# A change to a kernel

A Trainium2 kernel in Tile for eight cores. Each change is traced through the code before it is run; then its result is given, and at the end why.

## The kernel

This version passes the check below.

~~~python
import numpy as np
import concourse.bass as bass
from concourse import mybir
from concourse.masks import make_identity
from concourse.replica_groups import get_cc_xor_peer_info
AF = mybir.ActivationFunctionType
ALU = mybir.AluOpType
BF = mybir.dt.bfloat16
F16 = mybir.dt.float16
F32 = mybir.dt.float32
PSUM = bass.MemoryType.PSUM
P = 128
ALL = ("core_a", "core_b", "hbm")
TWO_PI = float(2 * np.pi)
MAGIC = 12582912.0
SAFE = 70.0
def input_shard_spec():
    return {
        "x": (ALL, None, None),
        "ctx_1024": (ALL, None, None),
        "fside_BxSx2_0": (ALL, None, None),
    }
def _consts():
    p = np.arange(P)
    j = p % 16
    t = np.zeros((P, 16), np.float32)
    t[:, 0] = 10000.0 ** (-((j % 8) // 2) / 4.0)
    t[:, 1] = np.where(p % 2 == 0, -1.0, 1.0)
    t[:, 2] = ((p // 16) % 2 == 0).astype(np.float32)
    t[:, 3] = ((p // 16) % 2 == 1).astype(np.float32)
    t[:, 4] = -0.5
    t[p, 8 + p // 16] = 1.0
    return t
def _onehot():
    t = np.zeros((16, 16, P), np.float16)
    for e in range(16):
        t[e, e, :] = 1.0
    return t.reshape(16, 16 * P)
def kernel(tc, ins, outs):
    nc = tc.nc
    te, ve, se, ge, sp = nc.tensor, nc.vector, nc.scalar, nc.gpsimd, nc.sync
    ET = mybir.EngineType
    with (
        tc.tile_pool(name="w", bufs=1) as w,
        tc.tile_pool(name="wk2", bufs=2) as wk2,
        tc.tile_pool(name="wk3", bufs=3) as wk3,
        tc.tile_pool(name="hp", bufs=8) as hp,
        tc.tile_pool(name="hq", bufs=4) as hq,
        tc.tile_pool(name="ew", bufs=11) as ewp,
        tc.tile_pool(name="t2", bufs=11) as t2p,
        tc.tile_pool(name="b8", bufs=3) as b8p,
        tc.tile_pool(name="ps", bufs=2, space=PSUM) as ps,
    ):
        def ew(shape):
            return ewp.tile(shape, BF, name="ew", tag="ew")
        def t2(shape, dt):
            return t2p.tile(shape, dt, name="t2", tag="t2")
        def b8(shape, dt):
            return b8p.tile(shape, dt, name="b8", tag="b8")
        def psA(shape, dt=F32):
            return ps.tile(shape, dt, name="A", tag="A", bufs=2)
        def psB(shape, dt=F32):
            return ps.tile(shape, dt, name="B", tag="B", bufs=4)
        pos = w.tile([P, 2, 2], BF, name="pos")
        se.dma_start(out=pos[:], in_=ins["fside_BxSx2_0"][0].rearrange("(t p) a -> p t a", p=P))
        cst = w.tile([P, 16], F32, name="cst")
        se.dma_start(out=cst[:], in_=nc.inline_tensor(_consts(), name="cst_tab")[:, :])
        xT = t2([P, 4, 256], BF)
        sp.dma_start_transpose(out=xT[:], in_=ins["x"][0])
        brow = w.tile([1, 1536], BF, name="brow")
        se.dma_start(out=brow[:, 0:512], in_=ins["L0_attn_bk"][:].unsqueeze(0))
        se.dma_start(out=brow[:, 512:1024], in_=ins["L0_attn_bv"][:].unsqueeze(0))
        se.dma_start(out=brow[:, 1024:1536], in_=ins["L0_xattn_bout"][:].unsqueeze(0))
        bqn = w.tile([16, 128], BF, name="bqn")
        se.dma_start(out=bqn[:], in_=ins["L0_attn_bq"][:].rearrange("(h d) -> h d", h=16))
        wkvT = ew([P, 2, 4, 512])
        sp.dma_start_transpose(out=wkvT[:, 0], in_=ins["L0_attn_Wk"][:, :])
        sp.dma_start_transpose(out=wkvT[:, 1], in_=ins["L0_attn_Wv"][:, :])
        wqT = [ew([P, 2, 4, 512]) for i in range(2)]
        for i in range(4):
            sp.dma_start_transpose(out=wqT[i // 2][:, i % 2], in_=ins["L0_attn_Wq"][i * 512:(i + 1) * 512, :])
        woT = [ew([P, 8, 512]) for i in range(2)]
        for i in range(4):
            sp.dma_start_transpose(out=woT[i // 2][:, (i % 2) * 4:(i % 2) * 4 + 4, :], in_=ins["L0_attn_Wo"][:, i * 512:(i + 1) * 512])
        ctxT = w.tile([P, 2, 256], BF, name="ctxT")
        sp.dma_start_transpose(out=ctxT[:], in_=ins["ctx_1024"][0])
        wx = ew([P, 4096])
        wkv = wx[:, 0:2048].rearrange("p (a f) -> p a f", a=2)
        sp.dma_start(out=wkv, in_=ins["L0_xattn_Wkv"][:, :].rearrange("(a p) f -> p a f", p=P))
        xwq = wx[:, 2048:4096].rearrange("p (a f) -> p a f", a=4)
        sp.dma_start(out=xwq, in_=ins["L0_xattn_Wq"][:, :].rearrange("(a p) f -> p a f", p=P))
        wy = ew([P, 4096])
        wout = wy[:, 0:2048].rearrange("p (a f) -> p a f", a=4)
        sp.dma_start(out=wout, in_=ins["L0_xattn_Wout"][:, :].rearrange("(a p) f -> p a f", p=P))
        xwS = wy[:, 2048:4096].rearrange("p (a f) -> p a f", a=4)
        gwT = w.tile([P, 4, 16], BF, name="gwT")
        sp.dma_start_transpose(out=gwT[:], in_=ins["L0_ffn_gate_w"][:, :])
        ebias = w.tile([P, 16], BF, name="ebias")
        sp.dma_start(out=ebias[:], in_=ins["L0_ffn_expert_bias"][:].unsqueeze(0).to_broadcast([P, 16]))
        oh = w.tile([16, 16, P], F16, name="oh")
        sp.dma_start(out=oh[:].rearrange("p a b -> p (a b)"), in_=nc.inline_tensor(_onehot(), name="oh_tab")[:, :])
        swg = w.tile([P, 4, 256], BF, name="swg")
        swu = w.tile([P, 4, 256], BF, name="swu")
        swd = w.tile([P, 2, 512], BF, name="swd")
        sp.dma_start_transpose(out=swg[:], in_=ins["L0_ffn_sw_gate"][:, :])
        sp.dma_start_transpose(out=swu[:], in_=ins["L0_ffn_sw_up"][:, :])
        sp.dma_start_transpose(out=swd[:], in_=ins["L0_ffn_sw_down"][:, :])
        wz = w.tile([P, 512], BF, name="wz")
        ve.memset(wz[:], 0.0)
        idb = w.tile([P, P], BF, name="idb")
        make_identity(nc, idb[:])
        idh = w.tile([P, P], F16, name="idh")
        ge.tensor_copy(idh[:], idb[:])
        ones = w.tile([1, 256], BF, name="ones")
        ve.memset(ones[:], 1.0)
        on128 = w.tile([P, P], BF, name="on128")
        ve.memset(on128[:], 1.0)
        va = w.tile([P, 2, 4, 129], F16, name="va")
        ge.memset(va[:, :, :, 128:129], 1.0)
        vx = w.tile([P, 2, 32, 17], F16, name="vx")
        ge.memset(vx[:, :, :, 16:17], 1.0)
        def ln_stats(src):
            st = wk3.tile([P, 6], F32, name="st")
            ve.bn_stats(st[:], src)
            mv = wk3.tile([P, 2], F32, name="mv")
            ve.bn_aggr(mv[:], st[:])
            rs = wk3.tile([P, 1], F32, name="rs")
            ve.tensor_scalar(rs[:], mv[:, 1:2], 1e-5, None, op0=ALU.add)
            ge.tensor_tensor(rs[:], rs[:], cst[:, 4:5], op=ALU.pow)
            return mv, rs
        def ln_hilo(src, hi, lo, act=False, stats=None, mid=None):
            mv, rs = stats or ln_stats(src)
            if mid:
                mid()
            xf = wk2.tile([P, 512], F32, name="xf", tag="xf")
            if act:
                nm = wk3.tile([P, 1], F32, name="nm")
                ve.scalar_tensor_tensor(nm[:], mv[:, 0:1], -1.0, rs[:], op0=ALU.mult, op1=ALU.mult)
                ve.tensor_scalar(hi, src, mv[:, 0:1], rs[:], op0=ALU.subtract, op1=ALU.mult)
                se.activation(xf[:], src, AF.Identity, scale=rs[:], bias=nm[:])
            else:
                ve.tensor_scalar(hi, src, mv[:, 0:1], rs[:], op0=ALU.subtract, op1=ALU.mult)
                ve.tensor_scalar(xf[:], src, mv[:, 0:1], rs[:], op0=ALU.subtract, op1=ALU.mult)
            ge.tensor_tensor(lo, xf[:], hi, op=ALU.subtract)
        def heat(n, pool=None):
            hot = (pool or psA)([P, 512])
            for i in range(n):
                te.matmul(hot[:], lhsT=wz[:, 0:P], rhs=wz[:], start=True, stop=True)
        def transpose_to(dst, src, t, pool=None):
            tp = (pool or psB)([P, 4, P], F16)
            for k in range(4):
                te.transpose(tp[:, k, :], src[:, t, k * P:(k + 1) * P], idh[:])
            ve.tensor_copy(dst[:, :, t * P:(t + 1) * P], tp[:])
        region = tc.manual_schedule(engines={ET.PE, ET.Activation, ET.DVE, ET.Pool})
        region.__enter__()
        warm = psB([P, 512])
        for i in range(9):
            te.matmul(warm[:], lhsT=wz[:, 0:P], rhs=wz[:], start=True, stop=True)
        prep = w.tile([P, 2, 8, 2, 8], BF, name="prep")
        for t in range(2):
            for a in range(2):
                ge.tensor_copy(prep[:, t, :, a, :], pos[:, t, a:a + 1].unsqueeze(2).to_broadcast([P, 8, 8]))
        pp = psB([P, 2, P], BF)
        for t in range(2):
            te.transpose(pp[:, t, :], prep[:, t].rearrange("p a b c -> p (a b c)"), idb[:])
        ang = t2([P, 2, 256], F32)
        ve.tensor_scalar(ang[:, 0, :], pp[:].rearrange("p a b -> p (a b)"), cst[:, 0:1], float(np.pi / 2), op0=ALU.mult, op1=ALU.add)
        ve.tensor_scalar(ang[:, 1, :], pp[:].rearrange("p a b -> p (a b)"), cst[:, 0:1], None, op0=ALU.mult)
        nrev = t2([P, 2, 256], F32)
        ve.tensor_scalar(nrev[:], ang[:], 1.0 / TWO_PI, MAGIC, op0=ALU.mult, op1=ALU.add)
        ve.tensor_scalar(nrev[:], nrev[:], -MAGIC, None, op0=ALU.add)
        ve.scalar_tensor_tensor(ang[:], nrev[:], -TWO_PI, ang[:], op0=ALU.mult, op1=ALU.add)
        lim = float(np.float32(3.1415925))
        ve.tensor_scalar(ang[:], ang[:], lim, -lim, op0=ALU.min, op1=ALU.max)
        CS = w.tile([P, 2, 256], F32, name="CS")
        se.activation(CS[:], ang[:], AF.Sin)
        ge.tensor_scalar(CS[:, 1, :], CS[:, 1, :], cst[:, 1:2], 0.0, op0=ALU.mult, op1=ALU.add)
        bqp = psB([P, 16], BF)
        te.transpose(bqp[:], bqn[:], idb[0:16, 0:16])
        nbq = w.tile([P, 16], F32, name="nbq")
        bq1 = w.tile([P, 16], F32, name="bq1")
        ve.tensor_scalar(nbq[:], bqp[:], -1.0, None, op0=ALU.mult)
        ve.tensor_scalar(bq1[:], bqp[:], 1.0, None, op0=ALU.add)
        sk = t2([P, 2, 512], BF)
        for t in range(2):
            kp = psB([P, 512])
            te.matmul(kp[:], lhsT=ones[:, 0:128], rhs=brow[:, 0:512], start=True, stop=False)
            for k in range(4):
                te.matmul(kp[:], lhsT=xT[:, k, t * P:(t + 1) * P], rhs=wkvT[:, 0, k, :], start=False, stop=k == 3)
            m_ = hq.tile([P, 512], BF, name="hq", tag="hq")
            se.activation(m_[:], kp[:], AF.Relu, scale=-1.0)
            e_ = hq.tile([P, 512], BF, name="hq", tag="hq")
            se.activation(e_[:], m_[:], AF.Exp, scale=-1.0)
            ve.scalar_tensor_tensor(sk[:, t, :], kp[:], 1.0, e_[:], op0=ALU.add, op1=ALU.max)
        for t in range(2):
            vp = psB([P, 512])
            te.matmul(vp[:], lhsT=ones[:, 0:128], rhs=brow[:, 512:1024], start=True, stop=False)
            for k in range(4):
                te.matmul(vp[:], lhsT=xT[:, k, t * P:(t + 1) * P], rhs=wkvT[:, 1, k, :], start=False, stop=k == 3)
            ve.tensor_copy(va[:, t, :, 0:128], vp[:].rearrange("p (g e) -> p g e", g=4))
        sq = b8([P, 16, 256], BF)
        aT = b8([P, 16, 256], F16)
        kv = w.tile([P, 4, 129], BF, name="kv")
        ats = {}
        qst = {}
        def q_mm(i):
            qp = psA([P, 4, 256])
            e_ = wk2.tile([P, 4, 256], BF, name="qe")
            m_ = wk2.tile([P, 4, 256], BF, name="qm")
            for f in range(4):
                for k in range(4):
                    te.matmul(qp[:, f, :], lhsT=wqT[i // 2][:, i % 2, k, f * P:(f + 1) * P], rhs=xT[:, k, :], start=k == 0, stop=k == 3)
            for f in range(4):
                h = i * 4 + f
                se.activation(m_[:, f, :], qp[:, f, :], AF.Relu, scale=-1.0, bias=nbq[:, h:h + 1])
            for f in (0, 2):
                se.activation(e_[:, f:f + 2, :], m_[:, f:f + 2, :], AF.Exp, scale=-1.0)
            qst[i] = (qp, e_)
        def q_fin(i):
            qp, e_ = qst[i]
            for f in range(4):
                h = i * 4 + f
                ve.scalar_tensor_tensor(sq[:, h, :], qp[:, f, :], bq1[:, h:h + 1], e_[:, f, :], op0=ALU.add, op1=ALU.max)
        def kv_all():
            for g in range(4):
                kvp = psB([P, 129])
                for t in range(2):
                    te.matmul(kvp[:], lhsT=sk[:, t, g * P:(g + 1) * P], rhs=va[:, t, g, :], start=t == 0, stop=t == 1)
                ve.tensor_copy(kv[:, g, :], kvp[:])
        def attn_mm(i):
            np_ = psB([P, 2, 4])
            for t in range(2):
                for j in range(4):
                    te.matmul(np_[:, t, j:j + 1], lhsT=sq[:, 4 * i + j, t * P:(t + 1) * P], rhs=kv[:, i, 128:129], start=True, stop=True)
            rec = wk2.tile([P, 2, 4, 1], F32, name="rec")
            ve.tensor_scalar(rec[:, :, :, 0], np_[:], 1e-6, None, op0=ALU.add)
            ve.reciprocal(rec[:], rec[:])
            for t in range(2):
                ap_ = psB([P, 4, P])
                for j in range(4):
                    te.matmul(ap_[:, j, :], lhsT=sq[:, 4 * i + j, t * P:(t + 1) * P], rhs=kv[:, i, 0:128], start=True, stop=True)
                at = hp.tile([P, 4, P], F16, name="h", tag="h")
                ve.tensor_tensor(at[:], ap_[:], rec[:, t].to_broadcast([P, 4, P]), op=ALU.mult)
                ats[i, t] = at
        def attn_tr(i):
            for t in range(2):
                tp = psB([P, 4, P], F16)
                for j in range(4):
                    te.transpose(tp[:, j, :], ats[i, t][:, j, :], idh[:])
                dst = aT[:, 4 * i:4 * i + 4, t * P:(t + 1) * P]
                if t == 0:
                    ve.tensor_copy(dst, tp[:])
                else:
                    se.copy(dst, tp[:])
        wkS = t2([P, 2, 512], BF)
        def swap(dst, src):
            v0 = src.rearrange("p a (f two) -> p a f two", two=2)
            v1 = dst.rearrange("p a (f two) -> p a f two", two=2)
            ge.tensor_copy(v1[:, :, :, 0], v0[:, :, :, 1])
            ge.tensor_copy(v1[:, :, :, 1], v0[:, :, :, 0])
        kM = [w.tile([P, 4, 256], F16, name=f"kM{o}") for o in range(2)]
        kr = t2([P, 4, 256], F16)
        def ctx_k(c):
            rp = psB([P, 2, 256])
            for s, l_ in enumerate((wkv, wkS)):
                for k in range(2):
                    te.matmul(rp[:, s, :], lhsT=l_[:, k, c * P:(c + 1) * P], rhs=ctxT[:, k, :], start=k == 0, stop=k == 1)
            t12 = wk3.tile([P, 2, 256], F16, name="t12")
            ve.tensor_tensor(t12[:], rp[:], CS[:], op=ALU.mult)
            ve.tensor_tensor(kr[:, c, :], t12[:, 0, :], t12[:, 1, :], op=ALU.add)
        kb = w.tile([P, 4, 8], F16, name="kb")
        def k_mask():
            for o in range(2):
                ve.tensor_scalar(kM[o][:], kr[:], cst[:, 2 + o:3 + o], None, op0=ALU.mult)
        kmx = w.tile([P, 4], F32, name="kmx")
        def k_max(i):
            ve.tensor_reduce(kmx[:, 2 * i:2 * i + 2], kr[:, 2 * i:2 * i + 2, :], axis=mybir.AxisListType.X, op=ALU.max, apply_absolute_value=True)
        def k_bound():
            ve.tensor_tensor(kb[:], cst[:, 8:16].unsqueeze(1).to_broadcast([P, 4, 8]), kmx[:].unsqueeze(2).to_broadcast([P, 4, 8]), op=ALU.mult)
        def ctx_v(t):
            vp = psB([P, 512])
            for k in range(2):
                te.matmul(vp[:], lhsT=ctxT[:, k, t * P:(t + 1) * P], rhs=wkv[:, k, 512:1024], start=k == 0, stop=k == 1)
            se.copy(vx[:, t, :, 0:16], vp[:].rearrange("p (h d) -> p h d", d=16))
        wo_ps = {}
        def wo(t, i):
            if i == 0:
                wo_ps[t] = psB([P, 512])
                for k in range(4):
                    te.matmul(wo_ps[t][:, k * P:(k + 1) * P], lhsT=xT[:, k, t * P:(t + 1) * P], rhs=idb[:], start=k == 0, stop=False)
            for h in range(4 * i, 4 * i + 4):
                te.matmul(wo_ps[t][:], lhsT=aT[:, h, t * P:(t + 1) * P], rhs=woT[h // 8][:, h % 8, :], start=False, stop=h == 15)
        x1h = t2([P, 2, 512], F16)
        x1l = t2([P, 2, 512], F16)
        x1T = t2([P, 4, 256], F16)
        q_mm(0)
        kv_all()
        q_fin(0)
        q_mm(1)
        attn_mm(0)
        q_fin(1)
        q_mm(2)
        attn_tr(0)
        q_mm(3)
        attn_mm(1)
        q_fin(2)
        wo(0, 0)
        attn_tr(1)
        attn_mm(2)
        swap(wkS[:], wkv[:, :, 0:512])
        swap(xwS, xwq)
        q_fin(3)
        wo(0, 1)
        ctx_v(0)
        attn_tr(2)
        ctx_v(1)
        attn_mm(3)
        wo(0, 2)
        ctx_k(0)
        attn_tr(3)
        ctx_k(1)
        ctx_k(2)
        ctx_k(3)
        k_mask()
        wo(0, 3)
        ln_hilo(wo_ps[0][:], x1h[:, 0, :], x1l[:, 0, :], act=True, mid=lambda: k_max(0))
        wo(1, 0)
        wo(1, 1)
        wo(1, 2)
        k_max(1)
        k_bound()
        heat(2)
        transpose_to(x1T, x1h, 0, psA)
        eg, eu, ed = {}, {}, {}
        def load_experts(k):
            g_, u_, d_ = ew([P, 4, 1024]), ew([P, 4, 1024]), ew([P, 2, 2048])
            sp.dma_start_transpose(out=g_[:], in_=ins["L0_ffn_w_gate"][4 * k:4 * k + 4].rearrange("e i h -> (e i) h"))
            sp.dma_start_transpose(out=u_[:], in_=ins["L0_ffn_w_up"][4 * k:4 * k + 4].rearrange("e i h -> (e i) h"))
            sp.dma_start_transpose(out=d_[:], in_=ins["L0_ffn_w_down"][4 * k:4 * k + 4].rearrange("e h i -> (e h) i"))
            eg[k], eu[k], ed[k] = g_, u_, d_
        for k in range(4):
            load_experts(k)
        qr = t2([P, 4, 256], F16)
        ob = t2([P, 2, 512], F16)
        oT = t2([P, 4, 256], F16)
        def qproj1(c):
            ts = slice(P, 2 * P)
            rp = psB([P, 2, P])
            for s, l_ in enumerate((xwq, xwS)):
                for k in range(4):
                    te.matmul(rp[:, s, :], lhsT=l_[:, k, c * P:(c + 1) * P], rhs=x1T[:, k, ts], start=k == 0, stop=k == 3)
            t12 = wk3.tile([P, 2, P], F16, name="t12", tag="t12")
            ve.tensor_tensor(t12[:], rp[:], CS[:, :, ts], op=ALU.mult)
            ve.tensor_tensor(qr[:, c, ts], t12[:, 0, :], t12[:, 1, :], op=ALU.add)
        def qproj(t, cc, pool=None):
            ts = slice(t * P, (t + 1) * P)
            rp = (pool or psB)([P, 2, 2, P])
            for c2 in range(2):
                c = cc * 2 + c2
                for s, l_ in enumerate((xwq, xwS)):
                    for k in range(4):
                        te.matmul(rp[:, c2, s, :], lhsT=l_[:, k, c * P:(c + 1) * P], rhs=x1T[:, k, ts], start=k == 0, stop=k == 3)
            t12 = wk3.tile([P, 2, 2, P], F16, name="t12")
            ve.tensor_tensor(t12[:], rp[:], CS[:, :, ts].unsqueeze(1).to_broadcast([P, 2, 2, P]), op=ALU.mult)
            ve.tensor_tensor(qr[:, cc * 2:cc * 2 + 2, ts], t12[:, :, 0, :], t12[:, :, 1, :], op=ALU.add)
        gsc = w.tile([P, 2], F32, name="gsc")
        gfl = w.tile([P, 2], F32, name="gfl")
        gi = w.tile([P, 1], mybir.dt.int32, name="gi")
        gps = {}
        aqs = {}
        def guard_abs(t):
            ts = slice(t * P, (t + 1) * P)
            aq = wk3.tile([P, 4, P], F16, name="aq", tag="t12")
            if t == 0:
                se.activation(aq[:], qr[:, :, ts], AF.Abs)
            else:
                ve.scalar_tensor_tensor(aq[:], qr[:, :, ts], -1.0, qr[:, :, ts], op0=ALU.mult, op1=ALU.max)
            aqs[t] = aq
        def guard_bound(t):
            aq = aqs[t]
            gp_ = psB([P, 33])
            for c in range(4):
                te.matmul(gp_[:, c * 8:c * 8 + 8], lhsT=aq[:, c, :], rhs=kb[:, c, :], start=True, stop=True)
            bm = wk3.tile([P, 1], F32, name="bm")
            ve.reduce_max(bm[:], gp_[:, 0:32], axis=mybir.AxisListType.X)
            vi = wk3.tile([P, 1], BF, name="vi")
            ve.tensor_scalar(vi[:], bm[:], 4.0 * SAFE, None, op0=ALU.is_gt)
            gps[t] = (gp_, vi)
        def guard_count(t):
            gp_, vi = gps[t]
            te.matmul(gp_[:, 32:33], lhsT=on128[:], rhs=vi[:], start=True, stop=True)
            ve.tensor_scalar(gsc[:, t:t + 1], gp_[:, 32:33], 0.5, 0.25, op0=ALU.is_lt, op1=ALU.mult)
            ve.tensor_scalar(gfl[:, t:t + 1], gp_[:, 32:33], 0.5, None, op0=ALU.is_gt)
            if t == 1:
                ve.tensor_tensor(gi[:], gfl[:, 0:1], gfl[:, 1:2], op=ALU.add)
        O = {}
        PTs = {}
        def logits(t, c, rr):
            ts = slice(t * P, (t + 1) * P)
            L = psA([P, 2, 2, 2, P])
            for o in range(2):
                for kt in range(2):
                    for r2 in range(2):
                        r = rr * 2 + r2
                        te.matmul(L[:, r2, o, kt, :], lhsT=kM[o][32 * r:32 * r + 32, c, kt * P:(kt + 1) * P],
                                  rhs=qr[32 * r:32 * r + 32, c, ts], start=True, stop=True)
            PT = wk3.tile([P, 2, 2, 2, P], BF, name="PT")
            se.activation(PT[:], L[:], AF.Exp, scale=gsc[:, t:t + 1])
            PTs[t, c, rr] = PT
        def pv(t, c, rr, warmers=0):
            if c % 2 == 0 and rr == 0:
                O[t, c // 2] = psB([P, 512])
            ob_, PT = O[t, c // 2], PTs[t, c, rr]
            O_ = ob_[:, 0:272].rearrange("p (h d) -> p h d", d=17)
            for r2 in range(2):
                for o in range(2):
                    head = c * 8 + (rr * 2 + r2) * 2 + o
                    for kt in range(2):
                        te.matmul(O_[:, head % 16, :], lhsT=PT[:, r2, o, kt, :], rhs=vx[:, kt, head, :], start=kt == 0, stop=kt == 1)
            for i in range(warmers):
                te.matmul(ob_[:, 272:512], lhsT=wz[:, 0:P], rhs=wz[:, 0:240], start=True, stop=True)
        def norm_o(t, half):
            O_ = O[t, half][:, 0:272].rearrange("p (h d) -> p h d", d=17)
            rc = wk2.tile([P, 16, 1], F32, name="rc")
            ve.reciprocal(rc[:], O_[:, :, 16:17])
            ve.tensor_tensor(ob[:, t, half * 256:(half + 1) * 256].rearrange("p (h d) -> p h d", d=16), O_[:, :, 0:16],
                             rc[:].to_broadcast([P, 16, 16]), op=ALU.mult)
        def trans_o(t, half):
            tp = psB([P, 2, P], F16)
            for j in range(2):
                te.transpose(tp[:, j, :], ob[:, t, half * 256 + j * P:half * 256 + (j + 1) * P], idh[:])
            ve.tensor_copy(oT[:, half * 2:half * 2 + 2, t * P:(t + 1) * P], tp[:])
        x2h = t2([P, 2, 512], F16)
        x2l = t2([P, 2, 512], F16)
        x2T = t2([P, 4, 256], F16)
        x2lT = t2([P, 4, 256], F16)
        cbT = w.tile([16, 256], F16, name="cbT")
        ebf = w.tile([P, 16], F32, name="ebf")
        ge.tensor_copy(ebf[:], ebias[:])
        post_ps = {}
        def post_res(t):
            op_ = post_ps[t] = psB([P, 512])
            te.matmul(op_[:], lhsT=ones[:, 0:128], rhs=brow[:, 1024:1536], start=True, stop=False)
            te.matmul(op_[:], lhsT=idh[:], rhs=x1h[:, t, :], start=False, stop=False)
            te.matmul(op_[:], lhsT=idh[:], rhs=x1l[:, t, :], start=False, stop=False)
        def post(t, act=False):
            op_ = post_ps[t]
            for k in range(4):
                te.matmul(op_[:], lhsT=oT[:, k, t * P:(t + 1) * P], rhs=wout[:, k, :], start=False, stop=k == 3)
            ln_hilo(op_[:], x2h[:, t, :], x2l[:, t, :], act)
        cbs = {}
        def router(t):
            ts = slice(t * P, (t + 1) * P)
            lg = psB([P, 16])
            for s, src in enumerate((x2T, x2lT)):
                for k in range(4):
                    te.matmul(lg[:], lhsT=src[:, k, ts], rhs=gwT[:, k, :], start=s == 0 and k == 0, stop=s == 1 and k == 3)
            sc = wk2.tile([P, 16], F32, name="sc")
            ve.tensor_scalar(sc[:], lg[:], -87.0, None, op0=ALU.max)
            se.activation(sc[:], sc[:], AF.Exp, scale=-1.0)
            ve.tensor_scalar(sc[:], sc[:], 1.0, None, op0=ALU.add)
            ve.reciprocal(sc[:], sc[:])
            sbb = wk2.tile([P, 16], F32, name="sbb")
            ve.tensor_tensor(sbb[:], sc[:], ebf[:], op=ALU.add)
            mx = wk2.tile([P, 8], F32, name="mx")
            ve.max(mx[:], sbb[:])
            mk = wk2.tile([P, 16], F32, name="mk")
            ve.tensor_scalar(mk[:], sbb[:], mx[:, 3:4], None, op0=ALU.is_ge)
            ve.tensor_tensor(mk[:], mk[:], sc[:], op=ALU.mult)
            sm = wk2.tile([P, 1], F32, name="sm")
            ve.reduce_sum(sm[:], mk[:], axis=mybir.AxisListType.X)
            ve.reciprocal(sm[:], sm[:])
            cb = wk2.tile([P, 16], F16, name="cb")
            ve.tensor_scalar(cb[:], mk[:], sm[:], None, op0=ALU.mult)
            cbs[t] = cb
        def comb_tr(t):
            cp = psB([16, P], F16)
            te.transpose(cp[:], cbs[t][:], idh[:])
            ve.tensor_copy(cbT[:, t * P:(t + 1) * P], cp[:])
        def expert(e):
            if e < 0:
                return swg, swu, swd, 0, 0
            return eg[e // 4], eu[e // 4], ed[e // 4], (e % 4) * 256, (e % 4) * 512
        FILL = tuple(range(-1, 7))
        def gate_up_t(gu, e, t):
            wg, wu, _, off, _ = expert(e)
            for s, w_ in enumerate((wg, wu)):
                for i in range(2):
                    for k in range(4):
                        te.matmul(gu[:, s, i, :], lhsT=w_[:, k, off + i * P:off + (i + 1) * P], rhs=x2T[:, k, t * P:(t + 1) * P], start=k == 0, stop=k == 3)
        def fill(e, evac):
            gu = psB([P, 2, 2, P])
            gate_up_t(gu, e, 0)
            evac(gub[:, e + 1], gu[:])
        def refill(group, first, count):
            with tc.For_i(0, count) as i:
                gu = psB([P, 2, 2, P])
                for s, w_ in enumerate((eg[group], eu[group])):
                    for h in range(2):
                        for k in range(4):
                            te.matmul(gu[:, s, h, :], lhsT=w_[:, k, bass.ds(i * 256 + h * P, P)], rhs=x2T[:, k, 0:P], start=k == 0, stop=k == 3)
                ve.tensor_copy(gub[:, bass.ds(i + first + 1, 1)].rearrange("p o a b c -> p (o a) b c"), gu[:])
        def row(ap, t):
            return ap[:, bass.ds(t, 1), :].rearrange("p o f -> p (o f)")
        def exact_xattn():
            with tc.For_i(0, 2) as t:
                with tc.For_i(0, 4) as c:
                    qm = wk2.tile([P, 8, P], F16, name="qm", tag="qm")
                    ve.tensor_tensor(qm[:], qr[:, bass.ds(c, 1), bass.ds(t * P, P)].to_broadcast([P, 8, P]), cst[:, 8:16].unsqueeze(2).to_broadcast([P, 8, P]), op=ALU.mult)
                    kc = wk2.tile([P, 256], F16, name="qe", tag="qe")
                    ve.tensor_tensor(kc[:].unsqueeze(1), kM[0][:, bass.ds(c, 1), :], kM[1][:, bass.ds(c, 1), :], op=ALU.add)
                    with tc.For_i(0, 4) as r:
                        L = psA([P, 2, 256])
                        for o in range(2):
                            te.matmul(L[:, o, :], lhsT=qm[:, bass.ds(r * 2 + o, 1), :].rearrange("p o q -> p (o q)"), rhs=kc[:], start=True, stop=True)
                        nm = wk3.tile([P, 2], F32, name="emax")
                        ve.reduce_max(nm[:], L[:], axis=mybir.AxisListType.X)
                        ve.tensor_scalar(nm[:], nm[:], -0.25, None, op0=ALU.mult)
                        Pq = wk3.tile([P, 2, 256], BF, name="PT", tag="PT")
                        for o in range(2):
                            se.activation(Pq[:, o, :], L[:, o, :], AF.Exp, scale=0.25, bias=nm[:, o:o + 1])
                        tp = psB([P, 2, 2, P], BF)
                        for o in range(2):
                            for kt in range(2):
                                te.transpose(tp[:, o, kt, :], Pq[:, o, kt * P:(kt + 1) * P], idb[:])
                        PT = wk3.tile([P, 2, 2, P], BF, name="PT", tag="PT")
                        ve.tensor_copy(PT[:], tp[:])
                        O_ = psB([P, 2, 17])
                        for o in range(2):
                            for kt in range(2):
                                te.matmul(O_[:, o, :], lhsT=PT[:, o, kt, :], rhs=vx[:, kt, bass.ds(c * 8 + (r * 2 + o), 1), :].rearrange("p o d -> p (o d)"),
                                          start=kt == 0, stop=kt == 1)
                        rc = wk2.tile([P, 2, 1], F32, name="rc2")
                        ve.reciprocal(rc[:], O_[:, :, 16:17])
                        ve.tensor_tensor(ob[:, bass.ds(t, 1), bass.ds(c * 128 + r * 32, 32)].rearrange("p o (h d) -> p (o h) d", d=16), O_[:, :, 0:16],
                                         rc[:].to_broadcast([P, 2, 16]), op=ALU.mult)
                tp = psB([P, 4, P], F16)
                for k in range(4):
                    te.transpose(tp[:, k, :], row(ob, t)[:, k * P:(k + 1) * P], idh[:])
                ve.tensor_copy(oT[:, :, bass.ds(t * P, P)], tp[:])
                op_ = psB([P, 512])
                te.matmul(op_[:], lhsT=ones[:, 0:128], rhs=brow[:, 1024:1536], start=True, stop=False)
                for src in (x1h, x1l):
                    te.matmul(op_[:], lhsT=idh[:], rhs=row(src, t), start=False, stop=False)
                for k in range(4):
                    te.matmul(op_[:], lhsT=oT[:, k, bass.ds(t * P, P)], rhs=wout[:, k, :], start=False, stop=k == 3)
                ln_hilo(op_[:], row(x2h, t), row(x2l, t))
                for src, dst in ((x2h, x2T), (x2l, x2lT)):
                    tp = psB([P, 4, P], F16)
                    for k in range(4):
                        te.transpose(tp[:, k, :], row(src, t)[:, k * P:(k + 1) * P], idh[:])
                    ve.tensor_copy(dst[:, :, bass.ds(t * P, P)], tp[:])
        steps = [(t, c, rr) for t in range(2) for c in range(4) for rr in range(2)]
        qproj(0, 0, psA)
        qproj(0, 1, psA)
        guard_abs(0)
        wo(1, 3)
        st1 = ln_stats(wo_ps[1][:])
        guard_bound(0)
        heat(3)
        guard_count(0)
        ln_hilo(wo_ps[1][:], x1h[:, 1, :], x1l[:, 1, :], stats=st1)
        gub = b8([P, 8, 2, 2, P], F16)
        hooks = {
            0: [lambda: heat(1, psB)],
            1: [lambda: heat(1, psB), lambda: transpose_to(x1T, x1h, 1)],
            2: [lambda: qproj1(0)],
            3: [lambda: qproj1(1)],
            4: [lambda: qproj1(2)],
            5: [lambda: qproj1(3), lambda: guard_abs(1), lambda: norm_o(0, 0)],
            6: [lambda: guard_bound(1)],
            7: [lambda: guard_count(1), lambda: trans_o(0, 0)],
            8: [lambda: post_res(0)],
            9: [lambda: norm_o(0, 1)],
            10: [lambda: trans_o(0, 1)],
            11: [lambda: post(0)],
            13: [lambda: norm_o(1, 0)],
            14: [lambda: trans_o(1, 0)],
            15: [lambda: transpose_to(x2T, x2h, 0)],
        }
        warmers = {2: 0, 3: 0, 4: 0, 5: 1, 8: 1, 11: 1, 15: 1}
        for i, s_ in enumerate(steps):
            logits(*s_)
            if i > 1:
                pv(*steps[i - 2], warmers.get(i, 4))
            for f in hooks.get(i, []):
                f()
            if i == 11:
                unsafe = nc.values_load(gi[0:1, 0:1], min_val=0, max_val=2)
        pv(*steps[14])
        fill(-1, ve.tensor_copy)
        pv(*steps[15])
        fill(0, ve.tensor_copy)
        norm_o(1, 1)
        transpose_to(x2lT, x2l, 0)
        fill(1, se.copy)
        trans_o(1, 1)
        router(0)
        fill(2, se.copy)
        post_res(1)
        post(1, act=True)
        fill(3, se.copy)
        fill(4, se.copy)
        comb_tr(0)
        with tc.If(unsafe > 0):
            exact_xattn()
            router(0)
            comb_tr(0)
            fill(-1, ve.tensor_copy)
            refill(0, 0, 4)
            refill(1, 4, 1)
        fill(5, se.copy)
        fill(6, se.copy)
        transpose_to(x2T, x2h, 1)
        transpose_to(x2lT, x2l, 1)
        cw = b8([P, 16, 256], F16)
        ge.memset(cw[:, 0, 0:2], 0.0)
        y = [psB([P, 512]) for _ in range(2)]
        for t in range(2):
            te.matmul(y[t][:], lhsT=idh[:], rhs=x2h[:, t, :], start=True, stop=False)
        def pair_mm(j, between=None):
            gu = psA([P, 2, 2, 2, P])
            for d in range(2):
                gate_up_t(gu[:, d], 2 * j - 1 + d, 1)
                if d == 0 and between:
                    between()
            return gu
        def pair_hidden(j, gu):
            h_ = hq.tile([P, 2, 2, 256], BF, name="hq", tag="hq")
            s_ = wk2.tile([P, 2, 2, 256], BF, name="xf", tag="xf")
            for t, src in ((0, gub[:, 2 * j:2 * j + 2]), (1, gu)):
                ts = slice(t * P, (t + 1) * P)
                se.activation(s_[:, :, :, ts], src[:, :, 0], AF.Silu)
                ve.tensor_tensor(h_[:, :, :, ts], src[:, :, 1], s_[:, :, :, ts], op=ALU.mult)
            return h_
        def pair_scale(j, h_):
            d = 1 if j == 0 else 0
            ve.tensor_tensor(h_[:, d:2], h_[:, d:2], cw[:, 2 * j - 1 + d:2 * j + 1, :].unsqueeze(2).to_broadcast([P, 2 - d, 2, 256]), op=ALU.mult)
        def hidden(e):
            wg, wu, _, off, _ = expert(e)
            h_ = hp.tile([P, 2, 256], BF, name="h", tag="h")
            s_ = wk3.tile([P, 2, 256], BF, name="sil")
            gu = psA([P, 2, 2, 256])
            for s, w_ in enumerate((wg, wu)):
                for i in range(2):
                    for k in range(4):
                        te.matmul(gu[:, s, i, :], lhsT=w_[:, k, off + i * P:off + (i + 1) * P], rhs=x2T[:, k, :], start=k == 0, stop=k == 3)
            se.activation(s_[:], gu[:, 0], AF.Silu)
            ve.tensor_tensor(h_[:], gu[:, 1], s_[:], op=ALU.mult)
            if e >= 0:
                ve.tensor_tensor(h_[:], h_[:], cw[:, e:e + 1, :].to_broadcast([P, 2, 256]), op=ALU.mult)
            return h_
        def down(h_, e, t):
            _, _, wd, _, off = expert(e)
            for i in range(2):
                te.matmul(y[t][:], lhsT=h_[:, i, t * P:(t + 1) * P], rhs=wd[:, i, off:off + 512], start=False, stop=e == 15 and i == 1)
        def cw_pair(e):
            cwp = psB([P, 2, 256])
            for j in range(2):
                te.matmul(cwp[:, j, :], lhsT=oh[:, e + j, :], rhs=cbT[:], start=True, stop=True)
            se.copy(cw[:, e:e + 2, :], cwp[:])
        LATE = 10
        every = [b8([P, 8, 512], BF) for _ in range(2)]
        gp = pair_mm(0, lambda: router(1))
        gp1 = pair_mm(1)
        hps = {0: pair_hidden(0, gp)}
        comb_tr(1)
        cw_pair(0)
        hps[1] = pair_hidden(1, gp1)
        cw_pair(2)
        pair_scale(0, hps[0])
        gp = pair_mm(2)
        pair_scale(1, hps[1])
        gp1 = pair_mm(3)
        hps[2] = pair_hidden(2, gp)
        cw_pair(4)
        cw_pair(6)
        pend = []
        prev = None
        for e in range(7, 16):
            if e % 2 == 0 and e >= 8:
                cw_pair(e)
            h_ = hidden(e)
            if e == 7:
                pair_scale(2, hps[2])
                hps[3] = pair_hidden(3, gp1)
                pair_scale(3, hps[3])
                for j in range(4):
                    for d in range(2):
                        for t in range(2):
                            down(hps[j][:, d], 2 * j - 1 + d, t)
            if prev is not None:
                down(prev[0], prev[1], 0)
                if prev[1] >= LATE:
                    pend.append(prev)
                else:
                    down(prev[0], prev[1], 1)
            prev = (h_, e)
        down(prev[0], prev[1], 0)
        for a in pend:
            down(a[0], a[1], 1)
        down(prev[0], prev[1], 1)
        def final(t):
            mv, rs = ln_stats(y[t][:])
            yo = w.tile([P, 512], BF, name=f"yo{t}")
            nm = wk3.tile([P, 1], F32, name="nm")
            ve.scalar_tensor_tensor(nm[:], mv[:, 0:1], -1.0, rs[:], op0=ALU.mult, op1=ALU.mult)
            ve.tensor_scalar(yo[:, 0:256], y[t][:, 0:256], mv[:, 0:1], rs[:], op0=ALU.subtract, op1=ALU.mult)
            se.activation(yo[:, 256:512], y[t][:, 256:512], AF.Identity, scale=rs[:], bias=nm[:])
            return yo
        with tc.collective(replica_groups=[list(range(8))], shared_outs=[e_[:] for e_ in every], sems=2) as cc:
            for t in range(2):
                yo = final(t)
                recv = cc.sems[t]
                ts = slice(t * P, (t + 1) * P)
                for arm in tc.SwitchCoreId([ET.Pool, ET.SP], n=128):
                    rank = arm.logical % 8
                    if rank == 0:
                        cc.wait_entry_barrier(synchronizes=[every[t][:]])
                        total = sum(bin(get_cc_xor_peer_info(arm.logical + r, r).peer_dma_mask).count("1") for r in range(1, 8))
                        cc.wait_inc(recv, total, acquire=[every[t][:]])
                        sp.dma_start(out=outs[0][0, ts, :], in_=yo[:])
                        sp.dma_start(out=outs[0][1:8, ts, :].rearrange("r p f -> p r f"), in_=every[t][:, 1:8, :])
                    else:
                        peer = get_cc_xor_peer_info(arm.logical, rank)
                        cc.remote_dma(every[t][:, rank, :], yo[:], remote_sem=recv, pid=peer.peer_pid,
                                      routing_id=peer.peer_routing_id, dma_engine_mask=peer.peer_dma_mask)
        region.__exit__(None, None, None)
~~~

## The check

Each version is built for the chip and then run in the instruction-level simulator with its race detector on. The run must end, and the outputs must be finite and agree with the reference within bounds. A version can fail by a data race, a semaphore race, a deadlock, NaN or inf, wrong values, a read of memory that it has not written, or a refusal by the build. The simulator fills memory that was never written with NaN and refuses most reads of bytes that still belong to an earlier tile. Tile gives a tile its slot at its first write; tiles of one tag take their slots in the order in which the code first writes them, while other ready work may be reordered; a deadlock over slots is found when the kernel is built.

## Change 1, to the kernel above

~~~diff
--- before.py
+++ after.py
@@ -177,9 +177,9 @@
         ge.tensor_scalar(CS[:, 1, :], CS[:, 1, :], cst[:, 1:2], 0.0, op0=ALU.mult, op1=ALU.add)
         bqp = psB([P, 16], BF)
         te.transpose(bqp[:], bqn[:], idb[0:16, 0:16])
-        nbq = w.tile([P, 16], F32, name="nbq")
+        bq0 = w.tile([P, 16], F32, name="bq0")
         bq1 = w.tile([P, 16], F32, name="bq1")
-        ve.tensor_scalar(nbq[:], bqp[:], -1.0, None, op0=ALU.mult)
+        ve.tensor_copy(bq0[:], bqp[:])
         ve.tensor_scalar(bq1[:], bqp[:], 1.0, None, op0=ALU.add)
         sk = t2([P, 2, 512], BF)
         for t in range(2):
@@ -206,15 +206,14 @@
         def q_mm(i):
             qp = psA([P, 4, 256])
             e_ = wk2.tile([P, 4, 256], BF, name="qe")
-            m_ = wk2.tile([P, 4, 256], BF, name="qm")
             for f in range(4):
                 for k in range(4):
                     te.matmul(qp[:, f, :], lhsT=wqT[i // 2][:, i % 2, k, f * P:(f + 1) * P], rhs=xT[:, k, :], start=k == 0, stop=k == 3)
             for f in range(4):
                 h = i * 4 + f
-                se.activation(m_[:, f, :], qp[:, f, :], AF.Relu, scale=-1.0, bias=nbq[:, h:h + 1])
+                se.activation(e_[:, f, :], qp[:, f, :], AF.Exp, bias=bq0[:, h:h + 1])
             for f in (0, 2):
-                se.activation(e_[:, f:f + 2, :], m_[:, f:f + 2, :], AF.Exp, scale=-1.0)
+                ge.tensor_scalar(e_[:, f:f + 2, :], e_[:, f:f + 2, :], 1.0, None, op0=ALU.min)
             qst[i] = (qp, e_)
         def q_fin(i):
             qp, e_ = qst[i]
@@ -240,7 +239,11 @@
                 for j in range(4):
                     te.matmul(ap_[:, j, :], lhsT=sq[:, 4 * i + j, t * P:(t + 1) * P], rhs=kv[:, i, 0:128], start=True, stop=True)
                 at = hp.tile([P, 4, P], F16, name="h", tag="h")
-                ve.tensor_tensor(at[:], ap_[:], rec[:, t].to_broadcast([P, 4, P]), op=ALU.mult)
+                if i == 3 and t == 1:
+                    for j in range(4):
+                        se.activation(at[:, j, :], ap_[:, j, :], AF.Copy, scale=rec[:, t, j])
+                else:
+                    ve.tensor_tensor(at[:], ap_[:], rec[:, t].to_broadcast([P, 4, P]), op=ALU.mult)
                 ats[i, t] = at
         def attn_tr(i):
             for t in range(2):
@@ -248,7 +251,7 @@
                 for j in range(4):
                     te.transpose(tp[:, j, :], ats[i, t][:, j, :], idh[:])
                 dst = aT[:, 4 * i:4 * i + 4, t * P:(t + 1) * P]
-                if t == 0:
+                if t == 0 and i != 2:
                     ve.tensor_copy(dst, tp[:])
                 else:
                     se.copy(dst, tp[:])
@@ -267,11 +270,11 @@
                     te.matmul(rp[:, s, :], lhsT=l_[:, k, c * P:(c + 1) * P], rhs=ctxT[:, k, :], start=k == 0, stop=k == 1)
             t12 = wk3.tile([P, 2, 256], F16, name="t12")
             ve.tensor_tensor(t12[:], rp[:], CS[:], op=ALU.mult)
-            ve.tensor_tensor(kr[:, c, :], t12[:, 0, :], t12[:, 1, :], op=ALU.add)
+            ge.tensor_tensor(kr[:, c, :], t12[:, 0, :], t12[:, 1, :], op=ALU.add)
         kb = w.tile([P, 4, 8], F16, name="kb")
         def k_mask():
             for o in range(2):
-                ve.tensor_scalar(kM[o][:], kr[:], cst[:, 2 + o:3 + o], None, op0=ALU.mult)
+                se.activation(kM[o][:], kr[:], AF.Copy, scale=cst[:, 2 + o:3 + o])
         kmx = w.tile([P, 4], F32, name="kmx")
         def k_max(i):
             ve.tensor_reduce(kmx[:, 2 * i:2 * i + 2], kr[:, 2 * i:2 * i + 2, :], axis=mybir.AxisListType.X, op=ALU.max, apply_absolute_value=True)
@@ -312,25 +315,21 @@
         q_fin(3)
         wo(0, 1)
         ctx_v(0)
+        attn_mm(3)
         attn_tr(2)
         ctx_v(1)
-        attn_mm(3)
         wo(0, 2)
         ctx_k(0)
         attn_tr(3)
         ctx_k(1)
-        ctx_k(2)
+        wo(0, 3)
+        ln_hilo(wo_ps[0][:], x1h[:, 0, :], x1l[:, 0, :], act=True, mid=lambda: ctx_k(2))
         ctx_k(3)
-        k_mask()
-        wo(0, 3)
-        ln_hilo(wo_ps[0][:], x1h[:, 0, :], x1l[:, 0, :], act=True, mid=lambda: k_max(0))
         wo(1, 0)
         wo(1, 1)
-        wo(1, 2)
-        k_max(1)
-        k_bound()
-        heat(2)
         transpose_to(x1T, x1h, 0, psA)
+        k_mask()
+        k_max(0)
         eg, eu, ed = {}, {}, {}
         def load_experts(k):
             g_, u_, d_ = ew([P, 4, 1024]), ew([P, 4, 1024]), ew([P, 2, 2048])
@@ -552,8 +551,11 @@
                     ve.tensor_copy(dst[:, :, bass.ds(t * P, P)], tp[:])
         steps = [(t, c, rr) for t in range(2) for c in range(4) for rr in range(2)]
         qproj(0, 0, psA)
+        k_max(1)
+        k_bound()
         qproj(0, 1, psA)
         guard_abs(0)
+        wo(1, 2)
         wo(1, 3)
         st1 = ln_stats(wo_ps[1][:])
         guard_bound(0)
~~~

### Trace

Step 1. The hunks, in order.
- `nbq` becomes `bq0`, [P,16] F32 in `w`, written by `ve.tensor_copy(bq0[:], bqp[:])`.
- `q_mm`: tile `m_` (tag `qm`) goes. ACT writes exp into `e_` (tag `qe`, 2 slots), and Pool clamps it in place.
- `attn_mm`: for i=3, t=1, four ACT copies with `scale=rec[:, t, j]` replace one DVE multiply.
- `attn_tr`: for i=2 both evacuations go to ACT.
- `ctx_k`: the add into `kr` moves from DVE to Pool.
- `k_mask`: the two masks move from DVE to ACT.
- Order: `attn_mm(3)` precedes `attn_tr(2)`; `ctx_k(2)` becomes the `mid` of the first `ln_hilo`; `ctx_k(3)`, `k_mask`, `k_max`, `k_bound` and `wo(1,2)` come later; `heat(2)` goes.

Step 2. Names and arithmetic of q. Does any reader of `nbq` remain? Its only reader was the Relu line, now replaced by `bias=bq0[:, h:h + 1]`. `bq0` is written in full from `bqp` before `q_mm(0)`, for h=0..15. The old value was exp(-relu(-(q+b))) = exp(min(q+b,0)); the new one is min(exp(q+b),1), which is equal. `q_fin` still takes max(q+b+1, e_). For q+b = -2 both give max(-1, 0.135); for 3 both give max(4, 1). The difference is overflow: exp now sees positive q, and infinity would appear above about 88. The min would restore 1 even then. The drawn magnitudes are not printed; a projection of that size is unlikely.

Step 3. Legality of the Pool clamp. `ge.tensor_scalar(e_[:, f:f+2, :], ..., 1.0, None, op0=ALU.min)` has SBUF for input and output, so the Trainium skill's PSUM page, which denies GpSimd any PSUM access, is not crossed. Each Pool element is read and written on its own partition, so no Q7 core reads another core's partitions. Whether the builder accepts a single-op min on Pool is not printed; nothing shown refuses it. Inputs f=0,1 come from two ACT writes and Tile tracks that dependency. DVE in `q_fin` reads after Pool.

Step 4. Queue order around `qe` and psA. `q_mm(0)` and `q_mm(1)` take the two slots. `q_mm(2)` needs e_0 and qp_0 released by `q_fin(0)`, written earlier; `q_mm(3)` needs `q_fin(1)`, also earlier. Could `q_fin(0)` on DVE wait on a Pool instruction stuck behind something later? Before the first clamp Pool holds the prep copies and the CS sign multiply, which waits on ACT Sin, itself ahead of the q exps. `swap` comes after the clamp of `q_mm(3)`. The chain only points backwards. Tag `qm` now belongs to `exact_xattn` alone at [P,8,P] F16, 2048 bytes, the same as `m_`, so no slot grows.

Step 5. The ACT multiply in `attn_mm(3)`. `rec` is [P,2,4,1], so `rec[:, 1, j]` is [P,1] F32, a per-partition scale. The PSUM page of the Trainium skill lists ScalarE as able to read PSUM, and the ScalarE page gives scale as an immediate or a per-partition pointer operand. Does Copy honour the scale? That page says a multiply by a constant and a plain copy run there; the tables page only says Copy has its own operand handling. The printed lines use scale pointers only with Identity and Exp, so this is a residual builder risk, shared with `k_mask`. The four slices j=0..3 cover all of `at`; with the old two-dimensional broadcast the numbers agree. Only ACT reads that bank for t=1, and `hp` holds exactly eight `at` tiles in 8 slots.

Step 6. B slots with the new order. W0 = `wo_ps[0]` sits in one of four slots from `wo(0,0)` until the ln reads. From `ctx_v(0)` on, the other three carry, in order: vp of `ctx_v(0)`, np_, ap_0, ap_1, tp, tp, vp, rp0, tp, tp, rp1, rp2, rp3, W1. Can one of them wait on a later PE instruction?
- vp is freed by an ACT copy.
- np_ and ap_0 are freed by DVE after `q_fin(3)`.
- ap_1 is freed by four ACT instructions that need only `rec`.
- Both tp of i=2 are freed by ACT, following those instructions.

Each consumer depends on PE work written earlier. `attn_mm(3)` needs `sq` heads 12..15, which `q_fin(3)` wrote before `wo(0,1)`. No cycle appears.

Step 7. The `mid` call. In `ln_hilo`, DVE runs bn_stats, bn_aggr and the eps add; Pool runs the pow; then `ctx_k(2)` issues PE rp2, the DVE multiply and the Pool add. After it DVE forms `nm` from `rs`. Pool order is pow, add for kr[2], `lo`; `lo` waits on ACT `xf` and DVE `hi`, neither of which waits on a later Pool item. W0 and rp2 occupy two slots, rp3 a third, W1 the fourth or a freed one. W1 cannot be starved: rp2 and rp3 are freed by DVE multiplies that need no later PE work.

Step 8. `t12` has 3 slots and its writers are ctx_k 0..3, then qproj, then `aq`. The fourth writer waits for the Pool add of ctx_k(0), which comes after `swap` on Pool. The swap must precede ctx_k(0) anyway, because `wkS` is its operand. No loop.

Step 9. Readers of `kr`. `k_mask` follows `ctx_k(3)`, so all four chunks are written. `k_max(0)` reads chunks 0..1 and `k_max(1)` chunks 2..3; together they fill `kmx` 0:4 before `k_bound`. `kb` is read first in `guard_bound(0)`, later still. `kM` is read first in `logits`, later than `k_mask`. Mask columns 2 and 3 of `cst` are the scales, F32 [P,1], and are loaded from the table.

Step 10. psA with the delayed work: the x1T transpose, qproj(0,0), qproj(0,1), the heat tile. Two slots suffice because DVE runs the transpose copy, `k_max(0)`, the first qproj pair, `k_max(1)`, `k_bound`, then the second pair. `k_max(1)` waits on Pool kr[3], which depends on nothing past rp3.

Step 11. W1 stays open across the qproj matmuls. Is its partial sum disturbed? `first_mm` clears bits in its own bank only, by the PSUM page, and the psA tiles lie in other banks. `wo(1,2)` and `wo(1,3)` add heads 8..15 with start=False and the stop at h=15, before `st1` reads. `aT` heads 8..15 were written by `attn_tr(2)` and `attn_tr(3)`. The last reader of `woT` is `wo(1,3)`, still before the logits, and the expert loads that need its slots wait on SP only; the first PE use of experts is far later.

Step 12. The t2 tag, 11 slots: first writes keep the order xT, ang, nrev, sk, wkS, kr, x1h, x1l, x1T, qr, ob. oT and the x2 tiles need five releases; ang, nrev, sk, wkS, kr and xT have their last readers written earlier.

Step 13. Weighing. No race, slot cycle or unwritten read was found, and the arithmetic is equivalent. The riskiest access is the ACT Copy with a pointer scale, `se.activation(kM[o][:], kr[:], AF.Copy, scale=cst[:, 2 + o:3 + o])`. Its data side is closed by `k_mask()` standing after `ctx_k(3)`; its operand form rests on the ScalarE scale rule. A build refusal there or at the Pool min is the main remaining way to fail. The forecast is a pass.

Verdict before the run: it passes the check (chance of passing: 85 in 100).

### Result

The version produced NaN or inf.

~~~text
concourse.bass_interp.WorkerFailure: Worker process crashed during simulation: 1 (exit code 1), 2 (exit code 1), 3 (exit code 1), 4 (exit code 1), 5 (exit code 1), 6 (exit code 1), 7 (exit code 1), 8 (exit code 1)
Worker 1 raised bass_rust.NonfiniteError: dt.float32@A_270_set:[[1024, 128], [1, 256]]_acted has 13 nonfinite elements, 0.0396728515625%
(The other workers' errors are in this exception's `raised`, and on stderr.)
~~~

## Trying a fix

Step 2 named this overflow but thought it unlikely. The stride 1024 and count 256 fit one `qp[:, f, :]` of tag A; 13 of 128 x 256 results, 0.0397 %, are nonfinite after `AF.Exp`. Clamping must precede exp; DVE can do it, since Pool cannot read PSUM.

~~~diff
--- before.py
+++ after.py
@@ -212,7 +212,7 @@
             for f in range(4):
                 h = i * 4 + f
-                se.activation(e_[:, f, :], qp[:, f, :], AF.Exp, bias=bq0[:, h:h + 1])
+                ve.tensor_scalar(e_[:, f, :], qp[:, f, :], bq0[:, h:h + 1], 0.0, op0=ALU.add, op1=ALU.min)
             for f in (0, 2):
-                ge.tensor_scalar(e_[:, f:f + 2, :], e_[:, f:f + 2, :], 1.0, None, op0=ALU.min)
+                se.activation(e_[:, f:f + 2, :], e_[:, f:f + 2, :], AF.Exp)
             qst[i] = (qp, e_)
         def q_fin(i):
~~~

Exp now sees only min(q+b, 0), so it stays within 0 to 1, with the same BF rounding as the old `m_`. No tile is added. The new DVE instructions wait only on matmuls written earlier, and the two `qe` slots are freed by earlier `q_fin` calls. The remaining risk is a fault hidden behind this one, chiefly in the `AF.Copy` lines with pointer scales or the later reordering. Chance of passing: 88 in 100.

The patched version passed the check.

The run confirms that bounding q+b at 0 before `AF.Exp` removes the overflow, and that the other hunks pass with it; it proves none of them alone, and the patched version was not run on a chip. The patch gives up the Pool clamp: DVE takes four added instructions per `q_mm`, while ACT keeps a single exp pass and `m_` stays gone.

## Why change 1 failed

The deciding rule is the check's: outputs being finite is not enough, because the simulator also raises on a nonfinite activated value on the way. A float32 exp is infinite once its argument exceeds about 88.7. Before the change `AF.Relu, scale=-1.0` with `nbq` kept the argument of exp at or below 0. Which `q_mm` call raised is not named.

Only the checker objects; a chip should still give the right output: the Trainium skill's ScalarE page says exp overflows far positive and gives +Inf for +Inf, min(inf, 1) is 1, and `q_fin` then takes q+b+1, the right value (not run).

The trace in hindsight. Step 2 found the overflow and then set it aside twice: "The min would restore 1 even then" and "a projection of that size is unlikely". The first judges the final value, while the check also covers values on the way. The second assumed a size for inputs that are not printed.

Printed lines argued against that assumption. The old Relu stage bounded the exponent, and so does the key path with `se.activation(m_[:], kp[:], AF.Relu, scale=-1.0)`. The router clamps at -87.0 before its exp, and `SAFE` with `exact_xattn` guards the logits. So the kernel guards each of these exps against large arguments.

Step 13 then dropped the point and ranked the ACT Copy scale and the Pool min as the main risks. The patched version keeps the Copy scales and passes, so that form is accepted. It drops the Pool min, so its run says nothing of that instruction; but change 1 itself failed in the simulation, after the build, so the build refused neither form.

To carry over. When an edit moves a clamp from before an exp to after it, check whether the raw argument can exceed about 88. A later min does not help where the check rejects an infinite intermediate.
